# Re-timing of the look-ahead projections (K, V, q and the context and x transposes) across the sixteen head steps of the attention loop

A Trainium2 kernel in raw Bass, reviewed for correctness before it was run.

## The reference

~~~python
import numpy as np
import jax
import jax.numpy as jnp
def _softmax(x, axis=-1):
    return jax.nn.softmax(x, axis=axis)
def _gelu(x):
    return jax.nn.gelu(x, approximate=True)
def _silu(x):
    return jax.nn.silu(x)
def _sigmoid(x):
    return jax.nn.sigmoid(x)
def _layernorm(x, axis=-1, eps=1e-05):
    m = jnp.mean(x, axis=axis, keepdims=True)
    v = jnp.var(x, axis=axis, keepdims=True)
    return (x - m) / jnp.sqrt(v + eps)
def _scatter_add(tgt, idx, src, axis=0):
    return tgt.at[idx].add(src)
def _segment_sum(src, seg, n):
    return jax.ops.segment_sum(src, seg, n)
kernel_name = 'mk_xattn_ffn_d1_seqx_r4_90878f'
def setup_inputs(seed: int=0):
    np.random.seed(seed)
    _w = jnp.asarray
    def _rec_inputs():
        import jax
        import jax.numpy as jnp
        _rk = jax.random.key(seed)
        x = -0.0002928 + 1 * jax.random.normal(jax.random.fold_in(_rk, 1), (32, 112, 256), jnp.float32)
        _lenS = 112 - jax.random.randint(jax.random.fold_in(_rk, 7), (32,), 0, max(1, 112 // 4) + 1, jnp.int32)
        _lenS2 = 375 - jax.random.randint(jax.random.fold_in(_rk, 8), (32,), 0, max(1, 375 // 4) + 1, jnp.int32)
        _ctx_768P = jax.random.normal(jax.random.fold_in(_rk, 11), (32, 16, 192), jnp.float32)
        _ctx_768c = jax.random.dirichlet(jax.random.fold_in(_rk, 511), 0.3 * jnp.ones((16,), jnp.float32), (32, 375))
        _ctx_768t = jnp.einsum('bsk,bkd->bsd', _ctx_768c, _ctx_768P)
        _ctx_768t = _ctx_768t * jax.lax.rsqrt(jnp.mean(jnp.square(_ctx_768t)) + 1e-12) * 0.953939
        ctx_768 = 2.09791e-05 + 1.00001 * (_ctx_768t + 0.3 * jax.random.normal(jax.random.fold_in(_rk, 611), (32, 375, 192), jnp.float32))
        return (x, ctx_768)
    x, ctx_768 = _rec_inputs()
    def _L0_xattn_setup():
        import jax, jax.numpy as jnp
        import numpy as np
        B, LQ, LKV = (2, 512, 512)
        C, CTX, H, DK = (256, 192, 16, 64)
        SCALE = DK ** (-0.5)
        key = jax.random.key(seed)
        kx, ky, kq, kkv, kp, kb = jax.random.split(key, 6)
        return {'x': jax.random.normal(kx, (B, LQ, C), dtype=jnp.float32), 'y': jax.random.normal(ky, (B, LKV, CTX), dtype=jnp.float32), 'Wq': jax.random.normal(kq, (C, H * DK), dtype=jnp.float32) * C ** (-0.5), 'Wkv': jax.random.normal(kkv, (CTX, 2 * H * DK), dtype=jnp.float32) * CTX ** (-0.5), 'Wproj': jax.random.normal(kp, (H * DK, C), dtype=jnp.float32) * (H * DK) ** (-0.5), 'bproj': jax.random.normal(kb, (C,), dtype=jnp.float32) * 0.01}
    _L0_xattn_all = _L0_xattn_setup()
    _L0_xattn_in = {k: v for k, v in _L0_xattn_all.items() if k in ('Wq', 'Wkv', 'Wproj', 'bproj')}
    del _L0_xattn_all
    def _L0_ffn_setup():
        import jax, jax.numpy as jnp
        import numpy as np
        FF_DIM = 512
        TOP_K = 2
        key = jax.random.key(seed)
        k1, k2, k3, k4 = jax.random.split(key, 4)
        B, S, D, E, F = (2, 512, 256, 8, FF_DIM)
        std = 0.006
        return {'x': jax.random.normal(k1, (B, S, D), dtype=jnp.float32), 'gate_w': jax.random.normal(k2, (D, E), dtype=jnp.float32) * 0.02, 'gate_up_w': jax.random.normal(k3, (E, D, 2 * F), dtype=jnp.float32) * std, 'down_w': jax.random.normal(k4, (E, F, D), dtype=jnp.float32) * std}
    _L0_ffn_all = _L0_ffn_setup()
    _L0_ffn_in = {k: v for k, v in _L0_ffn_all.items() if k in ('gate_w', 'gate_up_w', 'down_w')}
    del _L0_ffn_all
    return {'x': x, 'ctx_768': ctx_768, 'L0_xattn_Wq': _L0_xattn_in['Wq'], 'L0_xattn_Wkv': _L0_xattn_in['Wkv'], 'L0_xattn_Wproj': _L0_xattn_in['Wproj'], 'L0_xattn_bproj': _L0_xattn_in['bproj'], 'L0_ffn_gate_w': _L0_ffn_in['gate_w'], 'L0_ffn_gate_up_w': _L0_ffn_in['gate_up_w'], 'L0_ffn_down_w': _L0_ffn_in['down_w']}
def reference(x, ctx_768, L0_xattn_Wq, L0_xattn_Wkv, L0_xattn_Wproj, L0_xattn_bproj, L0_ffn_gate_w, L0_ffn_gate_up_w, L0_ffn_down_w):
    import jax
    import jax.numpy as jnp
    def _L0_xattn_ref(x, y, Wq, Wkv, Wproj, bproj):
        import jax, jax.numpy as jnp
        import numpy as np
        B, LQ, LKV = (2, 512, 512)
        C, CTX, H, DK = (256, 192, 16, 64)
        SCALE = DK ** (-0.5)
        b, lq, _ = x.shape
        lkv = y.shape[1]
        q = (x @ Wq).reshape(b, lq, H, DK).transpose(0, 2, 1, 3)
        kv = (y @ Wkv).reshape(b, lkv, 2, H, DK).transpose(2, 0, 3, 1, 4)
        k, v = (kv[0], kv[1])
        atten = jax.nn.softmax(jnp.einsum('bhid,bhjd->bhij', q, k) * SCALE, axis=-1)
        res = jnp.einsum('bhij,bhjd->bhid', atten, v)
        res = res.transpose(0, 2, 1, 3).reshape(b, lq, H * DK)
        out = res @ Wproj + bproj
        return out
    def _L0_ffn_ref(x, gate_w, gate_up_w, down_w):
        import jax, jax.numpy as jnp
        import numpy as np
        FF_DIM = 512
        TOP_K = 2
        B, S, D = x.shape
        E = gate_up_w.shape[0]
        F = down_w.shape[1]
        x_flat = x.reshape(B * S, D)
        router_logits = x_flat @ gate_w
        router_probs = jax.nn.softmax(router_logits, axis=-1)
        top_k_probs, top_k_idx = jax.lax.top_k(router_probs, TOP_K)
        top_k_probs = top_k_probs / jnp.sum(top_k_probs, axis=-1, keepdims=True)
        gate_up = jnp.einsum('nd,edh->enh', x_flat, gate_up_w)
        gate_out = gate_up[..., :F]
        up_out = gate_up[..., F:]
        hidden = jax.nn.silu(gate_out) * up_out
        expert_out = jnp.einsum('enf,efd->end', hidden, down_w)
        out_t = jnp.transpose(expert_out, (1, 0, 2))
        sel = jnp.take_along_axis(out_t, top_k_idx[:, :, None], axis=1)
        output = jnp.sum(sel * top_k_probs[:, :, None], axis=1)
        return output.reshape(B, S, D)
    x = x + _L0_xattn_ref(_layernorm(x, axis=-1), ctx_768, L0_xattn_Wq, L0_xattn_Wkv, L0_xattn_Wproj, L0_xattn_bproj)
    x = x + _L0_ffn_ref(_layernorm(x, axis=-1), L0_ffn_gate_w, L0_ffn_gate_up_w, L0_ffn_down_w)
    return x
_drawn_inputs = setup_inputs
def setup_inputs(seed=0):
    import zlib
    import numpy as np
    out = dict(_drawn_inputs(seed))
    spreads = {}
    factors = {'L0_xattn_bproj': 6.152,
     'L0_ffn_gate_w': 8.0,
     'L0_ffn_gate_up_w': 8.0,
     'L0_ffn_down_w': 8.0}
    for name, (base, spread) in spreads.items():
        noise = np.random.default_rng([zlib.crc32(name.encode()), seed]).standard_normal(out[name].shape)
        drawn = base * np.exp(spread * noise) if base else spread * noise
        out[name] = jnp.asarray(drawn.astype(out[name].dtype))
    for name, factor in factors.items():
        out[name] = (out[name] * factor).astype(out[name].dtype)
    return out
~~~

## The kernel before

This version passed the check below.

Parts that the change does not touch are left out, as marked.

~~~python
from contextlib import ExitStack
import numpy as np
import concourse.bass as bass
from concourse import mybir
from concourse.alu_op_type import AluOpType as ALU
F32 = mybir.dt.float32
F32R = mybir.dt.float32r
BF16 = mybir.dt.bfloat16
I32 = mybir.dt.int32
U32 = mybir.dt.uint32
ACT = mybir.ActivationFunctionType
AX = mybir.AxisListType
B, LQ, C = 32, 112, 256
LKV, CTX = 375, 192
H, DK = 16, 64
HD = H * DK
P = 128
NP = B // 2
KT, KR = 3, LKV // 3
LKE = LKV + 1
NJ = HD // P
HB = H // 2
CT = CTX - P
EPS = 1e-5
SCALE = DK ** -0.5
E, FF = 8, 512
TOK = B * LQ
CAP = TOK // P * P
assert CAP == TOK
STRIDE = CAP + P
NT = (2 * TOK + E * (P - 1)) // P
assert NT % 4 == 3
IDLE = NT - 2 * TOK // P
FJ = FF // P
def ahead(odd, step):
    out = []
    if step == 0 and odd:
        out += [("xT", 0), ("xT", 1)]
    if step % 2 == 1:
        out.append(("K", step // 2))
        if odd:
            out.append(("q", step // 2))
    if step in (2, 4, 6):
        out.append(("V", (1, step // 2 - 1)))
    if step in (10, 12, 14):
        out.append(("V", (0, step // 2 - 5)))
    if step == 8:
        out += [("yT", 0), ("yT", 1)]
    return [(odd, step, kind, a) for kind, a in out]
PAIR = [it for odd in (0, 1) for s in range(H) for it in ahead(odd, s)]
START = [(1, -1, "yT", 0), (1, -1, "yT", 1)] + [
    it for s in range(H) for it in ahead(1, s) if not (it[2] == "V" and it[3][0] == 1)]
LAST = [it for it in PAIR if it[2] not in ("q", "xT", "yT") and not (it[0] and it[2] == "K")
        and not (it[0] and it[2] == "V" and it[3][0] == 0)]
HEAD_ROWS = [slice(0, DK), slice(DK, P)]
def n_split(items):
    return sum(it[2] != "V" for it in items)
class Ahead:
    def __init__(self, i):
        self.items = START if i is None else LAST if isinstance(i, int) and i == NP - 1 else PAIR
        k = 0 if i is None else i
        base = 0 if i is None else 1
        self.first = i is None
        self.n0 = base * len(START) + k * len(PAIR)
        self.split0 = base * n_split(START) + k * n_split(PAIR)
        self.v0 = base * (len(START) - n_split(START)) + k * (len(PAIR) - n_split(PAIR))
        self.bank0 = base * len(START) % 2
    def at(self, odd, step):
        return [k for k, it in enumerate(self.items) if it[0] == odd and it[1] == step]
    def find(self, odd, kind, a):
        return [k for k, it in enumerate(self.items) if (it[0], it[2], it[3]) == (odd, kind, a)][0]
    def bank(self, k):
        return (self.bank0 + k) % 2
    def made(self, k):
        return self.n0 + k + 1
    def split(self, k):
        return self.split0 + n_split(self.items[:k + 1])
    def values(self, k):
        return self.v0 + k + 1 - n_split(self.items[:k + 1])
    def split_in_pair_before(self, odd, kind, a):
        k = [n for n, it in enumerate(PAIR) if (it[0], it[2], it[3]) == (odd, kind, a)][0]
        return self.split0 - n_split(PAIR[k + 1:])
    def values_in_pair_before(self, odd, kind, a):
        k = [n for n, it in enumerate(PAIR) if (it[0], it[2], it[3]) == (odd, kind, a)][0]
        return self.v0 - (len(PAIR[k + 1:]) - n_split(PAIR[k + 1:]))
def known(v):
    return isinstance(v, int)
def there(v, end):
    return not known(v) or 0 <= v < end
def over_pairs(eng, body, first=1, end=NP - 1, tail=True):
    for i in range(first):
        body(i)
    with eng.Fori(first, end) as i:
        body(i)
    for i in range(end, NP):
# ... lines 96 to 103 left out
def row_at(t, b):
    return t[:, b, :] if known(b) else t[:, bass.ds(b, 1), :].rearrange("p o k -> p (o k)")
def dram_at(t, b):
    return t[b] if known(b) else t[bass.ds(b, 1)].rearrange("o q c -> (o q) c")
def attention_and_experts(nc, x, ctx_in, Wq, Wkv, Wproj, bproj, gate_w, gate_up_w, down_w, out):
    x2_dram = nc.dram_tensor("x2_scratch", [B, LQ, C], F32).ap()
    bins = nc.dram_tensor("bins", [E * STRIDE + IDLE * P, C], F32).ap()
    y_dram = nc.dram_tensor("expert_rows", [NT * P, C], F32).ap()
    with ExitStack() as stack:
        base = (nc.sbuf_base + 63) // 64 * 64
        size = (nc.sbuf_usable_end - base) // 64 * 64 - 64
        stack.enter_context(nc.sbuf_tensor("arena", [P, size // 4], F32))
        place = {"at": base + 64}
        def sb(name, shape, dt):
            bytes_ = int(np.prod(shape[1:])) * (2 if dt == BF16 else 4)
            t = nc.alloc_sbuf_tensor_at(name, shape, dt, offset=place["at"])
            place["at"] += (bytes_ + 31) // 32 * 32
            assert place["at"] <= base + size, name
            return t
        def sem(name):
            return stack.enter_context(nc.semaphore(name))
# ... lines 125 to 141 left out
        pad_row = sb("pad_row", [P, E], I32)
        wgu_at = place["at"]
        raw = sb("raw", [P, 2, 2 * 2 * FF], F32)
        shared_from = place["at"]
        WqH = sb("WqH", [P, 2, HD], F32R)
        WqL = sb("WqL", [P, 2, HD], F32R)
# ... lines 148 to 150 left out
        WkvU = sb("WkvU", [CT, 2 * HD], F32R)
        WpH = sb("WpH", [P, NJ, C], F32R)
        WpL = sb("WpL", [P, NJ, C], F32R)
        gw = sb("gw", [P, 2, E], F32)
        bias = sb("bias", [LQ, C], F32)
# ... lines 156 to 159 left out
        K_hl = sb("K_hl", [P, H, LKE], F32R)
        q_h = sb("q_h", [P, NJ, 2 * LQ], F32R)
        q_l = sb("q_l", [P, NJ, 2 * LQ], F32R)
        q_hh = sb("q_hh", [P, H, 2 * LQ], F32R)
        V = sb("V", [KR, KT, HD], F32)
# ... lines 165 to 169 left out
        O_sb = sb("O_sb", [LQ, HD], F32)
        OT_h = sb("OT_h", [P, NJ, LQ], F32R)
        OT_l = sb("OT_l", [P, NJ, LQ], F32R)
        x_sb = sb("x_sb", [LQ, 2, C], F32)
        xn = sb("xn", [LQ, 2, C], F32)
# ... lines 175 to 200 left out
        inv_top = sb("inv_top", [LQ, 1], F32)
        part1_end = place["at"]
        wd_at = base + size - E * FJ * C * 4
        early = -(-(part1_end - wd_at) // (FJ * C * 4))
        place["at"] = wgu_at
        Wgu = sb("Wgu", [P, E, 2, 2, 2 * FF], F32R)
        h_in = sb("h_in", [P, 4, C], F32)
# ... lines 208 to 216 left out
        g_out = sb("g_out", [LQ, 4, C], F32)
        assert place["at"] <= wd_at
        place["at"] = wd_at
        Wd = sb("Wd", [P, E, FJ, C], F32)
        place["at"] = shared_from
        t_cmp = sb("t_cmp", [P, E, CAP // P], F32)
        n_tiles = sb("n_tiles", [P, E], F32)
# ... lines 224 to 234 left out
        banks = [stack.enter_context(nc.psum_tensor(f"bank{k}", [P, 512], F32)) for k in range(8)]
# ... lines 236 to 245 left out
        xres_in = [sem(f"xres_in{k}") for k in range(2)]
        made = sem("made")
        hi_done, lo_done = sem("hi_done"), sem("lo_done")
        v_done = sem("v_done")
        scores_made, max_done, exp_done = sem("scores_made"), sem("max_done"), sem("exp_done")
# ... lines 251 to 283 left out
        N_CONSTS = 18
        N_PLAN = 18
        block = stack.enter_context(nc.Block())
        @block.sync
        def _(sp):
# ... lines 289 to 305 left out
            sp.wait_ge(w_lo, 1)
            sp.dma_start(raw[:, 0, :], Wq.rearrange("(k p) n -> p k n", p=P)).then_inc(raw_in[0], 16)
            sp.wait_ge(w_lo, 2)
            sp.dma_start(raw[:, 1, :], Wproj.rearrange("(k p) n -> p k n", p=P)).then_inc(raw_in[1], 16)
            a = Ahead(None)
            sp.wait_ge(made, a.made(1))
            load_y(2, 0)
            sp.wait_ge(xn_done, 2)
            load_x(1)
            sp.wait_ge(made, a.made([k for k, it in enumerate(START) if it[2:] == ("yT", 1)][1]))
            load_y(3, 1)
            sp.wait_ge(consts, 1)
            for k in range(IDLE):
                r = E * STRIDE + k * P
                sp.dma_start(bins[r:r + P, :], zero[:]).then_inc(idle_out, 16)
            def pair(i):
                a = Ahead(i)
                if known(i) and i == NP - 2:
                    sp.wait_ge(w_lo, 4)
# ... lines 325 to 328 left out
                for odd in (0, 1):
# ... lines 330 to 337 left out
                    if not known(i) or i + 2 < NP:
                        sp.wait_ge(made, a.made(a.find(odd, "yT", 1)))
                        load_y(b + 4, odd)
                    if odd and (not known(i) or i + 2 < NP):
# ... lines 342 to 388 left out
        def _(pool):
# ... lines 390 to 414 left out
            def norm_x(pair):
# ... lines 416 to 420 left out
                if not known(pair) or pair > 0:
                    a = Ahead(pair - 2 if not known(pair) or pair > 1 else None)
                    pool.wait_ge(made, a.made(a.find(1, "xT", 1)))
                pool.wait_ge(rs1, pair + 1)
                pool.sem_inc(passed, 1)
# ... lines 426 to 490 left out
            last_four(0)
            with pool.Fori(1, B // 4) as i:
                last_four(i)
        @block.scalar
        def _(act):
            def hi_of_weight(dst, slot, loads, scale=1.0):
                act.wait_ge(raw_in[slot], 16 * loads)
                nc.scalar.mul(dst, raw[:, slot, :], scale).then_inc(w_hi, 1)
            def evacuate(a, k):
                odd, step, kind, arg = a.items[k]
                src = A_ps[a.bank(k)]
                act.wait_ge(made, a.made(k))
                if kind == "V":
                    half, t = arg
                    nc.scalar.copy(V[:, t, half * 512:half * 512 + 512], src[0:KR, :]).then_inc(v_done, 1)
                elif kind == "K":
                    for r, rows in enumerate(HEAD_ROWS):
                        last = nc.scalar.copy(K_hl[rows, 2 * arg + r, :], src[rows, 0:LKE])
                    last.then_inc(hi_done, 1)
                elif kind == "q":
                    for r, rows in enumerate(HEAD_ROWS):
                        nc.scalar.copy(q_hh[rows, 2 * arg + r, :], src[rows, 0:2 * LQ])
                    nc.scalar.copy(q_h[:, arg, :], src[:, 0:2 * LQ]).then_inc(hi_done, 1)
                elif kind == "yT":
                    slot = 0 if step < 0 else odd
                    dst = (yA_h if arg == 0 else yB)[:, slot, 0:LKV]
                    nc.scalar.copy(dst, src[:, 0:LKV]).then_inc(hi_done, 1)
                else:
                    nc.scalar.copy(xT_h[:, :, arg * LQ:arg * LQ + LQ],
                                   src[:, 0:2 * LQ].rearrange("p (k q) -> p k q", k=2)).then_inc(hi_done, 1)
            a = Ahead(None)
            evacuate(a, 0)
            evacuate(a, 1)
            hi_of_weight(WkvH[:], 0, 1)
            hi_of_weight(WkvT[:], 1, 2)
            evacuate(a, 2)
            evacuate(a, 3)
            hi_of_weight(WqH[:].rearrange("p k n -> p (k n)"), 0, 2, SCALE)
            for k in range(4, len(a.items)):
                evacuate(a, k)
            hi_of_weight(WpH[:].rearrange("p k n -> p (k n)"), 1, 3)
            def pair(i):
                a = Ahead(i) if there(i, NP) else None
                for odd in (0, 1):
                    b = 2 * i + odd
                    for s in range(H):
                        g = H * b + s
                        if there(g, B * H):
                            act.wait_ge(max_done, g + 1)
                            if not known(g) or g >= 2:
                                act.wait_ge(probT_made, g - 1)
                            nc.scalar.activation(prob[:, s % 2, :], S_ps[s % 2][0:LQ, 0:LKV], ACT.Exp,
                                                 bias=neg_max[:, s % 2:s % 2 + 1],
                                                 accum_out=row_sum[:, s // HB, s % HB:s % HB + 1]).then_inc(exp_done, 1)
                        items = a.at(odd, s) if a else []
                        for k in items[:1]:
                            evacuate(a, k)
                        if s % 2 == 1 and there(g - 1, B * H):
                            act.wait_ge(probT_made, g)
                            if not known(g) or g >= 3:
                                act.wait_ge(pv_made, g - 2)
                            nc.scalar.copy(probT[:, 0, :], PT_ps[0][0:KR, 0:KT * LQ]).then_inc(probT_even, 1)
                        if s in (3, 11) and there(b - (s == 3), B):
                            half = s == 3
                            n = 2 * (b - half) + half
                            act.wait_ge(OT_made, n + 1)
                            nc.scalar.copy(OT_h[:, 4 * half:4 * half + 4, :].rearrange("p j q -> p (j q)"),
                                           C_ps[:, 0:4 * LQ]).then_inc(OT_hi, 1)
                        for k in items[1:]:
                            evacuate(a, k)
                        if s == 13 and there(b - 1, B):
                            act.wait_ge(top_neg, b)
                            nc.scalar.activation(gates[:], C_ps[0:LQ, 0:E], ACT.Exp,
                                                 bias=neg_top[:, 0:1]).then_inc(gates_done, 1)
            over_pairs(act, pair)
            act.wait_ge(plan, N_PLAN)
            act.wait_ge(counts_made, B)
            act.wait_ge(x2_out[0], 16 * NP)
# ... lines 569 to 598 left out
        def _(dve):
            def norm_x(pair):
                dve.wait_ge(x_in, 16 * (pair + 1))
                if not known(pair) or pair > 0:
                    dve.wait_ge(xn_done, 2 * pair)
                for r in range(2):
                    nc.vector.bn_stats(stat1[:, r, :], x_sb[:, r, :]).then_inc(st1, 1)
                for r in range(2):
                    dve.wait_ge(st1, 2 * pair + 1 + r)
                    dve.sem_inc(passed, 1)
                    nc.vector.bn_aggr(mv1[:, r, :], stat1[:, r, :]).then_inc(ag1, 1)
            def low_part(a, k):
                odd, step, kind, arg = a.items[k]
                if kind == "V":
                    return
                src = A_ps[a.bank(k)]
                dve.wait_ge(hi_done, a.split(k))
                if kind == "K":
                    for r, rows in enumerate(HEAD_ROWS):
                        last = nc.vector.tensor_tensor(K_hl[HEAD_ROWS[1 - r], 2 * arg + r, :], src[rows, 0:LKE],
                                                       K_hl[rows, 2 * arg + r, :].bitcast(F32), ALU.subtract)
                    last.then_inc(lo_done, 1)
                    return
                if kind == "q":
                    for r, rows in enumerate(HEAD_ROWS):
                        nc.vector.tensor_copy(q_hh[HEAD_ROWS[1 - r], 2 * arg + r, :], q_h[rows, arg, :].bitcast(F32))
                    lo, ps, hi = q_l[:, arg, :], src[:, 0:2 * LQ], q_h[:, arg, :]
                elif kind == "yT":
                    slot = 0 if step < 0 else odd
                    if arg == 0:
                        lo, ps, hi = yA_l[:, slot, 0:LKV], src[:, 0:LKV], yA_h[:, slot, 0:LKV]
                    else:
                        lo, ps, hi = yB[CT:P, slot, 0:LKV], src[CT:P, 0:LKV], yB[CT:P, slot, 0:LKV]
                else:
                    lo, hi = xT_l[:, :, arg * LQ:arg * LQ + LQ], xT_h[:, :, arg * LQ:arg * LQ + LQ]
                    ps = src[:, 0:2 * LQ].rearrange("p (k q) -> p k q", k=2)
                nc.vector.tensor_tensor(lo, ps, hi.bitcast(F32), ALU.subtract).then_inc(lo_done, 1)
            a = Ahead(None)
            low_part(a, 0)
# ... lines 638 to 646 left out
            nc.vector.scalar_tensor_tensor(WqL[:].rearrange("p k n -> p (k n)"), raw[:, 0, :], SCALE,
                                           WqH[:].rearrange("p k n -> p (k n)").bitcast(F32),
                                           ALU.mult, ALU.subtract).then_inc(w_lo, 1)
            for k in range(4, len(a.items)):
                low_part(a, k)
            dve.wait_ge(w_hi, 4)
            nc.vector.tensor_tensor(WpL[:].rearrange("p k n -> p (k n)"), raw[:, 1, :],
                                    WpH[:].rearrange("p k n -> p (k n)").bitcast(F32), ALU.subtract).then_inc(w_lo, 1)
            def invert_sums(n, k):
                dve.wait_ge(exp_done, HB * n + HB)
                nc.vector.reciprocal(inv_sum[:], row_sum[:, k, :]).then_inc(inv_done, 1)
# ... lines 658 to 675 left out
            def choose(b):
                dve.wait_ge(gates_done, b + 1)
                dve.sem_inc(passed, 1)
                nc.vector.max(top[:], gates[:]).then_inc(top_done, 1)
                dve.wait_ge(top_done, b + 1)
                dve.sem_inc(passed, 1)
                nc.vector.max_index(top_i[:], top[:], gates[:]).then_inc(topi_done, 1)
            def mark(b):
                dve.wait_ge(topi_done, b + 1)
                nc.vector.tensor_copy(top_f[:], top_i[:, 0:2]).then_inc(topf_done, 1)
# ... lines 686 to 695 left out
                nc.vector.tensor_scalar(row_at(share, b), top[:, 0:2], inv_top[:, 0:1], None, ALU.mult).then_inc(kept, 1)
            def assign(b, slot):
                dve.wait_ge(counts_made, b + 1)
                nc.vector.tensor_tensor(bin_at[:], C_ps[0:LQ, 0:E], running[0:LQ, :], ALU.add).then_inc(binat_done, 1)
# ... lines 700 to 710 left out
            def pair(i):
                a = Ahead(i) if there(i, NP) else None
                for odd in (0, 1):
                    b = 2 * i + odd
                    for s in range(H):
                        g = H * b + s
                        if s == 2 and there(b - 1, B):
                            normalise(2 * b - 1, 1)
                        if s == 10 and there(b, B):
                            normalise(2 * b, 0)
                        if there(g, B * H):
                            dve.wait_ge(scores_made, g + 1)
                            nc.vector.tensor_reduce(neg_max[:, s % 2:s % 2 + 1], S_ps[s % 2][0:LQ, 0:LKV],
                                                    AX.X, ALU.max, negate=True).then_inc(max_done, 1)
                        items = a.at(odd, s) if a else []
                        for k in items[:1]:
                            low_part(a, k)
                        if s % 2 == 0 and there(g - 1, B * H):
                            dve.wait_ge(probT_made, g)
                            if not known(g) or g >= 3:
                                dve.wait_ge(pv_made, g - 2)
                            nc.vector.tensor_copy(probT[:, 1, :], PT_ps[1][0:KR, 0:KT * LQ]).then_inc(probT_odd, 1)
                        if s in (3, 11) and there(b - (s == 3), B):
                            half = int(s == 3)
                            dve.wait_ge(OT_hi, 2 * (b - half) + half + 1)
                            nc.vector.tensor_tensor(OT_l[:, 4 * half:4 * half + 4, :].rearrange("p j q -> p (j q)"),
                                                    C_ps[:, 0:4 * LQ],
                                                    OT_h[:, 4 * half:4 * half + 4, :].rearrange("p j q -> p (j q)").bitcast(F32),
                                                    ALU.subtract).then_inc(OT_lo, 1)
                        if s == 1 and there(b - 2, B):
                            assign(b - 2, odd)
                        if s == 5 and there(b - 1, B):
                            residual(i, b - 1, 1 - odd)
                        if s == 8 and there(b - 1, B):
                            dve.wait_ge(hnT_made, b)
                            nc.vector.tensor_copy(hnT[:].rearrange("p k q -> p (k q)"), C_ps[:, 0:2 * LQ]).then_inc(hnT_done, 1)
                        if s == 12 and not odd and (not known(i) or i + 1 < NP):
                            norm_x(i + 1)
                        if there(b - 1, B):
                            if s == 13:
                                dve.wait_ge(logits_made, b)
                                nc.vector.tensor_reduce(neg_top[:], C_ps[0:LQ, 0:E], AX.X, ALU.max,
                                                        negate=True).then_inc(top_neg, 1)
                            if s == 14:
                                choose(b - 1)
                            if s == 15:
                                mark(b - 1)
                        if s == 9 and there(b, B):
                            invert_sums(2 * b, 0)
                        if s == 1 and there(b - 1, B):
                            invert_sums(2 * b - 1, 1)
                        for k in items[1:]:
                            low_part(a, k)
            over_pairs(dve, pair)
            done = [0]
            def step(ins):
                done[0] += 1
                ins.then_inc(plan, 1)
                dve.wait_ge(plan, done[0])
            dve.wait_ge(running_done, B)
            dve.wait_ge(kept, 3 * B)
# ... lines 772 to 781 left out
            step(nc.vector.tensor_tensor(t_tc[:], t_te[:], cum[:].unsqueeze(1).to_broadcast([P, NT, E]), ALU.mult))
            step(nc.vector.tensor_reduce(prev[:], t_tc[:], AX.X, ALU.max))
            step(nc.vector.tensor_tensor(within[:], iota_t[:], prev[:], ALU.subtract))
            step(nc.vector.tensor_scalar(within[:], within[:], float(P), None, ALU.mult))
# ... lines 786 to 830 left out
        @block.tensor
        def _(pe):
            mm = nc.tensor.matmul
            def split_product(dst, pairs):
                todo = [(w, m) for wh, wl, mh, ml in pairs for w, m in ((wh, mh), (wh, ml), (wl, mh))]
                for n, (w, m) in enumerate(todo):
                    last = mm(dst, w, m, start=n == 0, stop=n == len(todo) - 1)
                return last
            def make(a, k, pair):
                odd, step, kind, arg = a.items[k]
                dst = A_ps[a.bank(k)]
                if not a.first or k >= 2:
                    if k >= 2:
                        if a.items[k - 2][2] == "V":
                            pe.wait_ge(v_done, a.values(k - 2))
                        else:
                            pe.wait_ge(lo_done, a.split(k - 2))
                    else:
                        pe.wait_ge(lo_done, a.split0 - 1 + k)
                slot = 1 - odd
                if kind == "yT":
                    slot = 0 if step < 0 else odd
                    pe.wait_ge(y_in[slot], 32 * (1 if a.first else pair + 2))
                    for t in range(KT):
                        last = nc.tensor.transpose(dst[:, t * KR:t * KR + KR], y_sb[:, slot, t, arg * P:arg * P + P],
                                                   ident[0:KR, 0:KR])
                elif kind == "xT":
                    pe.wait_ge(xn_done, 2 * (0 if a.first else pair + 1) + arg + 1)
                    for t in range(2):
                        last = nc.tensor.transpose(dst[:, t * LQ:t * LQ + LQ], xn[:, arg, t * P:t * P + P],
                                                   ident[0:LQ, 0:LQ])
                elif kind == "K":
                    if arg == 0:
                        pe.wait_ge(lo_done, context_split(a, odd))
                    c = slice(arg * P, arg * P + P)
                    last = product_ctx(dst[:, 0:LKE], c, slot, slice(0, LKE), True)
                elif kind == "q":
                    if arg == 0:
                        pe.wait_ge(lo_done, a.split(a.find(1, "xT", 1)))
                        if a.first:
                            pe.wait_ge(w_lo, 3)
                    c = slice(arg * P, arg * P + P)
                    last = split_product(dst[:, 0:2 * LQ], [(WqH[:, t, c], WqL[:, t, c], xT_h[:, t, :], xT_l[:, t, :])
                                                            for t in range(2)])
                else:
                    half, t = arg
                    if half:
                        slot = odd
                    c = slice(HD + half * 512, HD + half * 512 + 512)
                    last = product_ctx(dst[0:KR, :], c, slot, slice(t * KR, t * KR + KR), False)
                last.then_inc(made, 1)
            def product_ctx(dst, c, slot, rows, weights_stay):
                todo = [(WkvH[:, c], yA_h[:, slot, rows]), (WkvH[:, c], yA_l[:, slot, rows]),
                        (WkvL[:, c], yA_h[:, slot, rows]), (WkvT[:, c], yB[:, slot, rows]),
                        (WkvU[:, c], yB[0:CT, slot, rows])]
                for n, (w, y) in enumerate(todo):
                    last = mm(dst, w if weights_stay else y, y if weights_stay else w,
                              start=n == 0, stop=n == len(todo) - 1)
                return last
            def context_split(a, odd):
                if a.first:
                    return 2
                if odd:
                    return a.split(a.find(0, "yT", 1))
                return a.split_in_pair_before(1, "yT", 1)
            pe.wait_ge(consts, N_CONSTS)
            a = Ahead(None)
            for k in range(len(a.items)):
                if k == 4:
                    pe.wait_ge(w_lo, 2)
                make(a, k, None)
            def scores(a, i, odd, s, g):
                j, r = s // 2, s % 2
                if r == 0:
                    if odd:
                        pe.wait_ge(lo_done, a.split(a.find(0, "K", j)))
                    else:
                        pe.wait_ge(lo_done, a.split_in_pair_before(1, "q", j))
                if not known(g) or g >= 2:
                    pe.wait_ge(exp_done, g - 1)
                q = slice(odd * LQ, odd * LQ + LQ)
                dst, rows = S_ps[r][0:LQ, 0:LKE], HEAD_ROWS[r]
                mm(dst, q_hh[:, s, q], K_hl[:, s, :], start=True, stop=False)
                mm(dst, q_l[rows, j, q], K_hl[rows, s, :], start=False, stop=True).then_inc(scores_made, 1)
            def turn_prob(i, odd, s, g):
                k, nth = (s - 1) % 2, 8 * (2 * i + odd) + (s - 1) // 2
                pe.wait_ge(exp_done, g + 1)
                if not known(g) or g >= 2:
                    pe.wait_ge(probT_odd if k else probT_even, nth)
                for t in range(KT):
                    last = nc.tensor.transpose(PT_ps[k][0:KR, t * LQ:t * LQ + LQ],
                                               prob[:, k, t * KR:t * KR + KR], ident[0:LQ, 0:LQ])
                last.then_inc(probT_made, 1)
            def weigh(a, i, odd, s, g):
                k, nth, head = s % 2, 8 * (2 * i + odd) + (s - 2) // 2, (s - 2) % H
                if head % HB == 0:
                    if not known(g) or g >= HB:
                        pe.wait_ge(O_done, 2 * (2 * i + odd) + head // HB)
                    if head:
                        pe.wait_ge(v_done, a.values(a.find(odd, "V", (1, KT - 1))))
                    elif odd:
                        pe.wait_ge(v_done, a.values(a.find(0, "V", (0, KT - 1))))
                    else:
                        pe.wait_ge(v_done, a.values_in_pair_before(1, "V", (0, KT - 1)))
                pe.wait_ge(probT_odd if k else probT_even, nth + 1)
                for t in range(KT):
                    last = mm(O_ps[0:LQ, head % HB * DK:head % HB * DK + DK], probT[:, k, t * LQ:t * LQ + LQ],
                              V[:, t, head * DK:head * DK + DK], start=t == 0, stop=t == KT - 1)
                last.then_inc(pv_made, 1)
            def turn_O(half):
                for j in range(4):
                    last = nc.tensor.transpose(C_ps[:, j * LQ:j * LQ + LQ],
                                               O_sb[:, (4 * half + j) * P:(4 * half + j) * P + P], ident[0:LQ, 0:LQ])
                last.then_inc(OT_made, 1)
            def after_attention(b, s, odd):
                if s == 1 and there(b - 2, B):
# ... lines 947 to 955 left out
                if s == 5 and there(b - 1, B):
# ... lines 957 to 959 left out
                    split_product(C_ps[0:LQ, 0:C], [(OT_h[:, j, :], OT_l[:, j, :], WpH[:, j, :], WpL[:, j, :])
                                                    for j in range(NJ)]).then_inc(proj_made, 1)
                if s == 8 and there(b - 1, B):
                    pe.wait_ge(x2_done, b)
                    pe.wait_ge(hn_done, b)
                    for t in range(2):
                        last = nc.tensor.transpose(C_ps[:, t * LQ:t * LQ + LQ], hn[:, 1 - odd, t * P:t * P + P],
                                                   ident[0:LQ, 0:LQ])
                    last.then_inc(hnT_made, 1)
                if s == 11 and there(b, B):
                    pe.wait_ge(O_done, 2 * b + 1)
# ... lines 971 to 973 left out
                if s == 13 and there(b - 1, B):
# ... lines 975 to 979 left out
                    for t in range(2):
                        last = mm(C_ps[0:LQ, 0:E], hnT[:, t, :], gw[:, t, :], start=t == 0, stop=t == 1)
                    last.then_inc(logits_made, 1)
            def pair(i):
                a = Ahead(i) if there(i, NP) else None
                for odd in (0, 1):
                    b = 2 * i + odd
                    for s in range(H):
                        g = H * b + s
                        if there(g, B * H):
                            scores(a, i, odd, s, g)
                        items = a.at(odd, s) if a else []
                        for k in items[:1]:
                            make(a, k, i)
                        if there(g - 1, B * H):
                            turn_prob(i, odd, s, g - 1)
                        after_attention(b, s, odd)
                        if there(g - 2, B * H):
                            weigh(a, i, odd, s, g - 2)
                        for k in items[1:]:
                            make(a, k, i)
            over_pairs(pe, pair)
            pe.wait_ge(plan, N_PLAN)
            pe.wait_ge(running_done, B)
            def turn_rows(i, t, slot):
                pe.wait_ge(h_in_ld[slot], 16 * (i + 1))
                for j in range(2):
                    last = nc.tensor.transpose(hT_ps[:, j * P:j * P + P], h_in[:, slot, j * P:j * P + P], ident[:])
                last.then_inc(hT_made, 1)
            def experts_from(i, first, n):
                c = 4 * i + first + 1
                return nc.values_load_multi_w_load_instructions(
                    tile_expert[0:1, c:c + n] if known(i) else tile_expert[0:1, bass.ds(c, n)],
                    engines=(mybir.EngineType.PE,), min_val=0, max_val=E - 1)[1]
            def hidden(dst, e, slot, half):
                c = slice(half * FF, half * FF + FF)
                return split_product(dst, [(hT_h[:, slot, j, :], hT_l[:, slot, j, :], Wgu[:, e, 0, j, c], Wgu[:, e, 1, j, c])
                                           for j in range(2)])
            turn_rows(0, 0, 0)
            def four_tiles(i):
                experts = experts_from(i, -1, 4) + experts_from(i, 3, 1)
                for k in range(4):
# ... lines 1022 to 1029 left out
                    if there(t - 1, NT):
# ... lines 1031 to 1033 left out
                        for j in range(FJ):
                            last = nc.tensor.transpose(hidT_ps[:, j * P:j * P + P], hid[:, j * P:j * P + P], ident[:])
                        last.then_inc(hidT_made, 1)
                    if there(t + 1, NT):
                        turn_rows(i if k < 3 else i + 1, t + 1, (k + 1) % 4)
# ... lines 1039 to 1042 left out
                    if there(t - 1, NT):
# ... lines 1044 to 1049 left out
                        for j in range(FJ):
                            last = mm(down_ps[(k + 1) % 2][:, 0:C], hidT[:, j, :], Wd[:, experts[k], j, :],
                                      start=j == 0, stop=j == FJ - 1)
                        last.then_inc(down_made, 1)
            over_tiles(four_tiles, pe)
_INS = ["x", "ctx_768", "L0_xattn_Wq", "L0_xattn_Wkv", "L0_xattn_Wproj", "L0_xattn_bproj",
        "L0_ffn_gate_w", "L0_ffn_gate_up_w", "L0_ffn_down_w"]
def kernel(**inputs):
# ... lines 1058 to 1061 left out
    for name in _INS:
        a = np.ascontiguousarray(inputs[name])
        arrays[f"in_{name}"] = a
        args.append(nc.dram_tensor(f"in_{name}", a.shape, mybir.dt.from_np(a.dtype), kind="ExternalInput").ap())
    out = nc.dram_tensor("out", (B, LQ, C), F32, kind="ExternalOutput").ap()
    attention_and_experts(nc, *args, out)
    r = run_bass_kernel_spmd(nc, [arrays], core_ids=[0])
    return r.results[0]["out"]
~~~

## The change

The change spreads the look-ahead work for the next batch rows more evenly over the head steps. Each step now has a place before the scores and a place at its end, so that ScalarE evacuates a projection before it turns to that step's softmax. K for a head pair is made one step later, and the last pair's K moves to step 0 of the batch row that uses it. Short VectorE jobs such as `mark`, `invert_sums` and `assign` move ahead of the low-part subtractions, and the waits are recomputed from the new item lists.

~~~diff
--- before.py
+++ after.py
@@ -31,27 +31,32 @@
 NT = (2 * TOK + E * (P - 1)) // P
 assert NT % 4 == 3
 IDLE = NT - 2 * TOK // P
 FJ = FF // P
+Q_STEPS = [3, 5, 7, 8, 9, 11, 13, 15]
 def ahead(odd, step):
-    out = []
-    if step == 0 and odd:
-        out += [("xT", 0), ("xT", 1)]
-    if step % 2 == 1:
-        out.append(("K", step // 2))
-        if odd:
-            out.append(("q", step // 2))
-    if step in (2, 4, 6):
-        out.append(("V", (1, step // 2 - 1)))
-    if step in (10, 12, 14):
-        out.append(("V", (0, step // 2 - 5)))
-    if step == 8:
-        out += [("yT", 0), ("yT", 1)]
-    return [(odd, step, kind, a) for kind, a in out]
+    first, last = [], []
+    if step % 2 == 0:
+        first.append(("K", (step // 2 - 1) % NJ))
+    if step in (3, 5, 7):
+        first.append(("V", (1, (step - 3) // 2)))
+    if step == 9:
+        first.append(("yT", 0))
+    if step == 10:
+        last.append(("yT", 1))
+    if step in (11, 13, 15):
+        first.append(("V", (0, (step - 11) // 2)))
+    if odd and step in (0, 2):
+        last.append(("xT", step // 2))
+    if odd and step in Q_STEPS:
+        last.append(("q", Q_STEPS.index(step)))
+    return [(odd, step, kind, a, place) for place, items in enumerate((first, last)) for kind, a in items]
 PAIR = [it for odd in (0, 1) for s in range(H) for it in ahead(odd, s)]
-START = [(1, -1, "yT", 0), (1, -1, "yT", 1)] + [
-    it for s in range(H) for it in ahead(1, s) if not (it[2] == "V" and it[3][0] == 1)]
-LAST = [it for it in PAIR if it[2] not in ("q", "xT", "yT") and not (it[0] and it[2] == "K")
+START = [(1, -1, "yT", 0, 0), (1, -1, "yT", 1, 0)] + [
+    it for s in range(H) for it in ahead(1, s)
+    if not (it[2] == "V" and it[3][0] == 1) and it[2:4] != ("K", NJ - 1)]
+LAST = [it for it in PAIR if it[2] not in ("q", "xT", "yT")
+        and not (it[0] and it[2] == "K" and it[3] != NJ - 1)
         and not (it[0] and it[2] == "V" and it[3][0] == 0)]
 HEAD_ROWS = [slice(0, DK), slice(DK, P)]
 def n_split(items):
     return sum(it[2] != "V" for it in items)
@@ -64,10 +69,10 @@
         self.n0 = base * len(START) + k * len(PAIR)
         self.split0 = base * n_split(START) + k * n_split(PAIR)
         self.v0 = base * (len(START) - n_split(START)) + k * (len(PAIR) - n_split(PAIR))
         self.bank0 = base * len(START) % 2
-    def at(self, odd, step):
-        return [k for k, it in enumerate(self.items) if it[0] == odd and it[1] == step]
+    def at(self, odd, step, place):
+        return [k for k, it in enumerate(self.items) if (it[0], it[1], it[4]) == (odd, step, place)]
     def find(self, odd, kind, a):
         return [k for k, it in enumerate(self.items) if (it[0], it[2], it[3]) == (odd, kind, a)][0]
     def bank(self, k):
         return (self.bank0 + k) % 2
@@ -76,10 +81,10 @@
     def split(self, k):
         return self.split0 + n_split(self.items[:k + 1])
     def values(self, k):
         return self.v0 + k + 1 - n_split(self.items[:k + 1])
-    def split_in_pair_before(self, odd, kind, a):
-        k = [n for n, it in enumerate(PAIR) if (it[0], it[2], it[3]) == (odd, kind, a)][0]
+    def split_in_pair_before(self, odd, kinds, a):
+        k = max(n for n, it in enumerate(PAIR) if it[0] == odd and it[2] in kinds and it[3] == a)
         return self.split0 - n_split(PAIR[k + 1:])
     def values_in_pair_before(self, odd, kind, a):
         k = [n for n, it in enumerate(PAIR) if (it[0], it[2], it[3]) == (odd, kind, a)][0]
         return self.v0 - (len(PAIR[k + 1:]) - n_split(PAIR[k + 1:]))
@@ -311,9 +316,9 @@
             sp.wait_ge(made, a.made(1))
             load_y(2, 0)
             sp.wait_ge(xn_done, 2)
             load_x(1)
-            sp.wait_ge(made, a.made([k for k, it in enumerate(START) if it[2:] == ("yT", 1)][1]))
+            sp.wait_ge(made, a.made([k for k, it in enumerate(START) if it[2:4] == ("yT", 1)][1]))
             load_y(3, 1)
             sp.wait_ge(consts, 1)
             for k in range(IDLE):
                 r = E * STRIDE + k * P
@@ -496,9 +501,9 @@
             def hi_of_weight(dst, slot, loads, scale=1.0):
                 act.wait_ge(raw_in[slot], 16 * loads)
                 nc.scalar.mul(dst, raw[:, slot, :], scale).then_inc(w_hi, 1)
             def evacuate(a, k):
-                odd, step, kind, arg = a.items[k]
+                odd, step, kind, arg = a.items[k][:4]
                 src = A_ps[a.bank(k)]
                 act.wait_ge(made, a.made(k))
                 if kind == "V":
                     half, t = arg
@@ -534,18 +539,17 @@
                 for odd in (0, 1):
                     b = 2 * i + odd
                     for s in range(H):
                         g = H * b + s
+                        for k in (a.at(odd, s, 0) if a else ()):
+                            evacuate(a, k)
                         if there(g, B * H):
                             act.wait_ge(max_done, g + 1)
                             if not known(g) or g >= 2:
                                 act.wait_ge(probT_made, g - 1)
                             nc.scalar.activation(prob[:, s % 2, :], S_ps[s % 2][0:LQ, 0:LKV], ACT.Exp,
                                                  bias=neg_max[:, s % 2:s % 2 + 1],
                                                  accum_out=row_sum[:, s // HB, s % HB:s % HB + 1]).then_inc(exp_done, 1)
-                        items = a.at(odd, s) if a else []
-                        for k in items[:1]:
-                            evacuate(a, k)
                         if s % 2 == 1 and there(g - 1, B * H):
                             act.wait_ge(probT_made, g)
                             if not known(g) or g >= 3:
                                 act.wait_ge(pv_made, g - 2)
@@ -555,9 +559,9 @@
                             n = 2 * (b - half) + half
                             act.wait_ge(OT_made, n + 1)
                             nc.scalar.copy(OT_h[:, 4 * half:4 * half + 4, :].rearrange("p j q -> p (j q)"),
                                            C_ps[:, 0:4 * LQ]).then_inc(OT_hi, 1)
-                        for k in items[1:]:
+                        for k in (a.at(odd, s, 1) if a else ()):
                             evacuate(a, k)
                         if s == 13 and there(b - 1, B):
                             act.wait_ge(top_neg, b)
                             nc.scalar.activation(gates[:], C_ps[0:LQ, 0:E], ACT.Exp,
@@ -607,9 +611,9 @@
                     dve.wait_ge(st1, 2 * pair + 1 + r)
                     dve.sem_inc(passed, 1)
                     nc.vector.bn_aggr(mv1[:, r, :], stat1[:, r, :]).then_inc(ag1, 1)
             def low_part(a, k):
-                odd, step, kind, arg = a.items[k]
+                odd, step, kind, arg = a.items[k][:4]
                 if kind == "V":
                     return
                 src = A_ps[a.bank(k)]
                 dve.wait_ge(hi_done, a.split(k))
@@ -721,10 +725,17 @@
                         if there(g, B * H):
                             dve.wait_ge(scores_made, g + 1)
                             nc.vector.tensor_reduce(neg_max[:, s % 2:s % 2 + 1], S_ps[s % 2][0:LQ, 0:LKV],
                                                     AX.X, ALU.max, negate=True).then_inc(max_done, 1)
-                        items = a.at(odd, s) if a else []
-                        for k in items[:1]:
+                        if s == 15 and there(b - 1, B):
+                            mark(b - 1)
+                        if s == 1 and there(b - 1, B):
+                            invert_sums(2 * b - 1, 1)
+                        if s == 9 and there(b, B):
+                            invert_sums(2 * b, 0)
+                        if s == 1 and there(b - 2, B):
+                            assign(b - 2, odd)
+                        for k in (a.at(odd, s, 0) if a else ()):
                             low_part(a, k)
                         if s % 2 == 0 and there(g - 1, B * H):
                             dve.wait_ge(probT_made, g)
                             if not known(g) or g >= 3:
@@ -736,10 +747,8 @@
                             nc.vector.tensor_tensor(OT_l[:, 4 * half:4 * half + 4, :].rearrange("p j q -> p (j q)"),
                                                     C_ps[:, 0:4 * LQ],
                                                     OT_h[:, 4 * half:4 * half + 4, :].rearrange("p j q -> p (j q)").bitcast(F32),
                                                     ALU.subtract).then_inc(OT_lo, 1)
-                        if s == 1 and there(b - 2, B):
-                            assign(b - 2, odd)
                         if s == 5 and there(b - 1, B):
                             residual(i, b - 1, 1 - odd)
                         if s == 8 and there(b - 1, B):
                             dve.wait_ge(hnT_made, b)
@@ -752,15 +761,9 @@
                                 nc.vector.tensor_reduce(neg_top[:], C_ps[0:LQ, 0:E], AX.X, ALU.max,
                                                         negate=True).then_inc(top_neg, 1)
                             if s == 14:
                                 choose(b - 1)
-                            if s == 15:
-                                mark(b - 1)
-                        if s == 9 and there(b, B):
-                            invert_sums(2 * b, 0)
-                        if s == 1 and there(b - 1, B):
-                            invert_sums(2 * b - 1, 1)
-                        for k in items[1:]:
+                        for k in (a.at(odd, s, 1) if a else ()):
                             low_part(a, k)
             over_pairs(dve, pair)
             done = [0]
             def step(ins):
@@ -836,9 +839,9 @@
                 for n, (w, m) in enumerate(todo):
                     last = mm(dst, w, m, start=n == 0, stop=n == len(todo) - 1)
                 return last
             def make(a, k, pair):
-                odd, step, kind, arg = a.items[k]
+                odd, step, kind, arg = a.items[k][:4]
                 dst = A_ps[a.bank(k)]
                 if not a.first or k >= 2:
                     if k >= 2:
                         if a.items[k - 2][2] == "V":
@@ -861,8 +864,10 @@
                                                    ident[0:LQ, 0:LQ])
                 elif kind == "K":
                     if arg == 0:
                         pe.wait_ge(lo_done, context_split(a, odd))
+                    if arg == NJ - 1:
+                        slot = odd
                     c = slice(arg * P, arg * P + P)
                     last = product_ctx(dst[:, 0:LKE], c, slot, slice(0, LKE), True)
                 elif kind == "q":
                     if arg == 0:
@@ -891,22 +896,24 @@
                 if a.first:
                     return 2
                 if odd:
                     return a.split(a.find(0, "yT", 1))
-                return a.split_in_pair_before(1, "yT", 1)
+                return a.split_in_pair_before(1, ("yT",), 1)
             pe.wait_ge(consts, N_CONSTS)
             a = Ahead(None)
             for k in range(len(a.items)):
-                if k == 4:
+                if k == 3:
                     pe.wait_ge(w_lo, 2)
                 make(a, k, None)
             def scores(a, i, odd, s, g):
                 j, r = s // 2, s % 2
                 if r == 0:
-                    if odd:
+                    if j == NJ - 1:
+                        pe.wait_ge(lo_done, a.split(a.find(odd, "K", j)))
+                    elif odd:
                         pe.wait_ge(lo_done, a.split(a.find(0, "K", j)))
                     else:
-                        pe.wait_ge(lo_done, a.split_in_pair_before(1, "q", j))
+                        pe.wait_ge(lo_done, a.split_in_pair_before(1, ("K", "q"), j))
                 if not known(g) or g >= 2:
                     pe.wait_ge(exp_done, g - 1)
                 q = slice(odd * LQ, odd * LQ + LQ)
                 dst, rows = S_ps[r][0:LQ, 0:LKE], HEAD_ROWS[r]
@@ -985,19 +992,18 @@
                 for odd in (0, 1):
                     b = 2 * i + odd
                     for s in range(H):
                         g = H * b + s
+                        for k in (a.at(odd, s, 0) if a else ()):
+                            make(a, k, i)
                         if there(g, B * H):
                             scores(a, i, odd, s, g)
-                        items = a.at(odd, s) if a else []
-                        for k in items[:1]:
-                            make(a, k, i)
                         if there(g - 1, B * H):
                             turn_prob(i, odd, s, g - 1)
                         after_attention(b, s, odd)
                         if there(g - 2, B * H):
                             weigh(a, i, odd, s, g - 2)
-                        for k in items[1:]:
+                        for k in (a.at(odd, s, 1) if a else ()):
                             make(a, k, i)
             over_pairs(pe, pair)
             pe.wait_ge(plan, N_PLAN)
             pe.wait_ge(running_done, B)
~~~

## The check

The check is the build for the chip, then a run in the instruction-level simulator with its race detector on. The run must end, and the outputs must be finite and agree with the reference within bounds. The ways it can end:

A. it passes
B. a data race: two accesses to the same memory (SBUF, PSUM or DRAM) that nothing orders, a PSUM bank conflict among them
C. a semaphore race: a wait that different increments can meet, or an increment or clear that is not ordered with a wait and can change what the wait sees
D. deadlock or hang: instructions wait on each other for ever, whether the build finds the cycle, the simulator stops, or the run times out
E. NaN or inf turns up in an output or on the way
F. wrong values: finite, but they differ from the reference by more than the check allows
G. a read of memory that was never written or still holds another tile's data, or an access out of bounds
H. the build refuses the kernel: no space, an operand or instruction that the hardware rules do not allow, or a check of the builder such as low-precision accumulation
I. the chip stops the program with an error

## The review, before the run

**New lists.** START has 24 items: yT0, yT1, xT0, K0, xT1, q0, and so on, ending K6 (21), V(0,2) (22), q7 (23). It holds 21 split items and 3 V items. PAIR has 42 items, 30 split and 12 V. Both lengths are even, so `bank0` is 0 for every pair and the banks alternate consistently.

**Startup order.** K0 is now item 3, and `if k == 3: pe.wait_ge(w_lo, 2)` guards it. ScalarE scales both context weights before `evacuate(a, 3)`. If the unseen VectorE lines follow the same order, with the weights before `low_part(a, 2)` and `low_part(a, 3)`, nothing cycles. q0 waits for `w_lo` 3 and xT1's split, both reachable.

**K_hl.** K j is made at step 2j+2, after the scores of heads 2j and 2j+1. K7 is made at step 0 of the next row, with `slot = odd`. The scores wait for `a.find(odd, "K", j)` when j is 7, and otherwise for `a.find(0, "K", j)` in the odd row and for the later of K and q through `max(...)` in the even row. For j = 4 and 5 K comes after q, and the max covers that. Safe.

**q and xT.** q j sits in the last place at steps 3, 5, 7, 8, 9, 11, 13, 15, always after the scores of head 2j+1. xT is rewritten at odd steps 0 and 2, after the previous q7. Safe.

**V and context slots.** V half 1 is rewritten from step 3, after the weighing of heads 14 and 15 at steps 0 and 1. V half 0 is rewritten from step 11, after head 7 at step 9. yT rewrites slot `odd` at steps 9 and 10, after K7 and V(1,·) have read it. Safe.

**Moved VectorE jobs.** Their producers come earlier or in the same step: `counts_made` at step 1, and `exp_done` from step 15 or step 7. No new cycle appears.

**LAST.** It keeps K7 and V half 1 for the odd row and drops q, xT, yT and the next row's work. The lookups it needs resolve.

**A_ps reuse, the least trusted place.** `make` frees a bank by waiting for item k-2. For k >= 2 it distinguishes V (`v_done`) from split items (`lo_done`). For k < 2 it still uses `pe.wait_ge(lo_done, a.split0 - 1 + k)`. That line assumes the previous list's last two items are both split items. This held before, when the list ended K7, q7. It now ends V(0,2), q7.

- Pair 0, k = 0 is K7, in bank 0. The previous occupant of bank 0 is START item 22, V(0,2).
- `split0` is 21, so the wait is `lo_done >= 20`. That count belongs to K6 (item 21), which used bank 1.
- V(0,2) is released only by ScalarE's `nc.scalar.copy(V[:, t, ...], src[0:KR, :]).then_inc(v_done, 1)`, the third `v_done`. Nothing in this `make` waits for it.
- `low_part` returns at once for V, so a `lo_done` count of 20 says nothing about that copy.

No other TensorE wait closes the gap. At startup only q7 lies between, and it waits for K6's split again. In the loop, odd step 15 has TensorE wait for the exp of step 14, the step-13 even `probT` copy and the step-14 odd copy. ScalarE issues all of its part before the V(0,2) copy.

The exp of step 15 does follow that copy, but it is first awaited by `turn_prob` at the next step 0. K7 is made there in the first place, before it. The first `v_done` wait comes in `weigh` at step 2.

So TensorE's K7 write to `A_ps[0]` is unordered with ScalarE's read of V(0,2), on overlapping partitions and columns 0:376. The Trainium skill's PSUM page counts such a pair on one bank and quadrant as a collision. The copy may often finish first in time, but no semaphore enforces it, and the pattern repeats at every pair boundary. k = 1 is correct: `lo_done >= 21` is q7.

Chances: A 8%, B 80%, C 2%, D 5%, E 1%, F 2%, G 1%, H 1%, I 0%.

Forecast: B

## The result

The version failed with a data race.

~~~text
PsumBankConflict: PSUM bank conflict (core 0): Activation READ(bank4) and the earlier PE WRITE(bank4) both use PSUM bank 4, partitions 0-31, and nothing orders them: the earlier instruction is PE instruction #118 and engine Activation is only synchronized with PE instructions through #108. Two engines may not access one 2048-byte PSUM bank within the same 32-partition quadrant at the same time, reads included and whether or not their bytes overlap (here partitions 0-127 on PE and 0-124 on Activation): the bank is one single-ported RAM per partition and the hardware does not arbitrate. On trn2 the NEFF runs to completion and NRT reports TRAINIUM_NC_ERROR_TYPE_PSUM_COLLISION (NRT_EXEC_COMPLETED_WITH_ERR, code 1004), a colliding read can return corrupted data and a colliding Activation or DVE write is mostly dropped; measured for every pairing of a PE write, an Activation read or write and a DVE read or write in one block, clean across quadrants and across banks. Order the two with a semaphore wait, or put them on different banks. (neuron-cc's scheduler fences such pairs, in a pass concourse does not run; Tile serializes the accesses to each PSUM bank.)
Prior Instruction I-3815 :  PE Matmult out=[dt.float32@bank4_set:[[512, 128], [1, 376]]] in=[dt.float32r@yB_81_set:[[752, 128], [1, 376]], dt.float32r@WkvT_72_set+896:[[2048, 128], [1, 128]]] start_tensor_calc=False stop_tensor_calc=False tile_size=(128, 128) tile_position=(0, 0) 
Current Instruction I-1150 : ACT TensorCopy wait:S[made]>=23 out=[dt.float32@V_86_set+2048:[[3072, 125], [1, 512]]] in=[dt.float32@bank4_set:[[512, 125], [1, 512]]]  update:S[v_done]++1
~~~

## The repair

A later version passed the same check. Against the failing version:

~~~diff
--- before.py
+++ after.py
@@ -842,20 +842,22 @@
             def make(a, k, pair):
                 odd, step, kind, arg = a.items[k][:4]
                 dst = A_ps[a.bank(k)]
                 if not a.first or k >= 2:
                     if k >= 2:
                         if a.items[k - 2][2] == "V":
                             pe.wait_ge(v_done, a.values(k - 2))
                         else:
                             pe.wait_ge(lo_done, a.split(k - 2))
+                    elif k == 0:
+                        pe.wait_ge(v_done, a.v0)
                     else:
-                        pe.wait_ge(lo_done, a.split0 - 1 + k)
+                        pe.wait_ge(lo_done, a.split0)
                 slot = 1 - odd
                 if kind == "yT":
                     slot = 0 if step < 0 else odd
                     pe.wait_ge(y_in[slot], 32 * (1 if a.first else pair + 2))
                     for t in range(KT):
                         last = nc.tensor.transpose(dst[:, t * KR:t * KR + KR], y_sb[:, slot, t, arg * P:arg * P + P],
                                                    ident[0:KR, 0:KR])
                 elif kind == "xT":
                     pe.wait_ge(xn_done, 2 * (0 if a.first else pair + 1) + arg + 1)
~~~

## Why

The fault is a stale wait on a shared PSUM bank. `make` alternates between two `A_ps` banks and must wait until the item two places earlier has been evacuated. For k >= 2 it looks at that item's kind: `v_done` for a V item, `lo_done` for a split item. For the first two items of a pair's list it kept one formula, `pe.wait_ge(lo_done, a.split0 - 1 + k)`. That formula assumes that the last two items of the list before are both split items.

Before the change this held. Step 15 of the odd row appended `("K", step // 2)` and then `("q", step // 2)`, so START and PAIR both ended K7, q7. The new `ahead` puts `("V", (0, (step - 11) // 2))` in the first place of step 15 and q7 in the last place. Both lists now end V(0,2), q7, and K7 of the even row opens the next list.

Numbers at the first boundary: START has 24 items, 21 of them split.

- V(0,2) is item 22 and uses `A_ps[0]`.
- Pair 0 has `bank0` = 0, so its item 0, K7, also uses `A_ps[0]`.
- K7 waits for `lo_done` >= 21 - 1 + 0 = 20. That count belongs to K6, item 21, which used the other bank.
- ScalarE releases V(0,2) with `.then_inc(v_done, 1)`. `low_part` returns at once for V, so no `lo_done` increment stands for that copy, and the count of 20 does not follow it.
- q7, the only item between, also waits for `lo_done` 20.

The message names this pair. The Activation copy has `S[made]>=23`, which is `made(22)`. It writes `V_86_set+2048`, which is t = 2 of half 0. The PE write reads `WkvT_72_set+896`, and 896 = 7 * 128, so it is K7, with `yB` at slot 0, the even row.

The instruction numbers fit too. If #108 is the last matmul of V(0,2), six matmuls for q7 make 109 to 114 and five for K7 make 115 to 119. The fourth of K7, the `WkvT` one, is #118. Activation knows PE only through #108, by `made`, and PE knows nothing of Activation's copy.

The repair adds `elif k == 0: pe.wait_ge(v_done, a.v0)`. `a.v0` is the number of V items in all earlier lists, 3 for pair 0. The last of them is V(0,2) in START and in PAIR alike, so the wait ends only when the copy out of that bank is complete. This is a real ordering edge, not a way round the checker.

The other line, `pe.wait_ge(lo_done, a.split0)`, is now reached only for k = 1. There the old formula gave the same value, so it changes nothing in what runs.

By the code the same gap stood at every later pair boundary, since PAIR ends the same way. The failing run stopped at the first. The message lists the PE write as the earlier instruction, but it does not show how the two overlapped in simulated time. No run shows how far V or the output would have been wrong.

## On a chip

Yes, though whether it shows in a given run depends on timing. The skill's PSUM page says that a TensorE write and a ScalarE read in one bank and quadrant at once raise a collision error with status 1004, and that the colliding read mostly returns wrong data. By the code, even without an exact overlap, a K7 write that lands before the copy overwrites columns 0 to 375 of V(0,2); no chip run is shown.

## The review in hindsight

The review found the fault and chose the right letter. The deciding step was to put the last two items of the new list beside `pe.wait_ge(lo_done, a.split0 - 1 + k)` and to work out pair 0: "the wait is `lo_done >= 20`. That count belongs to K6 (item 21), which used bank 1." It then looked for another edge that might close the gap. It traced the exp and `probT` waits and showed that the exp of step 15 is awaited only after K7 is made. The message confirms the shared bank (it calls it bank 4; the lines that define `A_ps` are left out), both instructions and the 376 columns.

One remark went beyond the code: "The copy may often finish first in time". Nothing was counted for it, and the tool listed the PE write as the earlier of the two. The forecast did not rest on it. The remark "For j = 4 and 5 K comes after q" leaves out j = 6, where q6 is at step 13 and K6 at step 14; the max covers that case too.

## What to carry to other kernels

When a work list that rotates through shared banks is reordered, recheck the waits at its seams: the first items of a list reuse the banks of the last items of the list before. A constant such as "total minus one" may encode which kinds of item used to stand there. For each bank, name the previous occupant, the engine that reads it last and the semaphore which that read increments, and check that the next writer waits on that one or on a count that shows that read complete. On PSUM a missing edge between two engines can mean a bank collision as well as an overwrite.
